# A change to a kernel

A Trainium2 kernel in raw Bass. Each change is traced through the code before it is run; then its result is given, and at the end why.

## The inputs

From the reference program:

~~~python
kernel_name = 'mk_vit_tower_d1_tok_img256_r4_f797e7'
~~~

The reference program's inputs, by name, type and shape:

~~~text
x: float32 [64, 1, 96, 96]
L0_tok_conv_w: float32 [4, 1, 2, 2]
L0_tok_conv_b: float32 [4]
L0_tok_wq: float32 [64, 64]
L0_tok_bq: float32 [64]
L0_tok_wk: float32 [64, 64]
L0_tok_bk: float32 [64]
L0_tok_wv: float32 [64, 64]
L0_tok_bv: float32 [64]
L0_tok_wo: float32 [64, 64]
L0_tok_bo: float32 [64]
L0_attn_nu_log: float32 [64]
L0_attn_theta_log: float32 [64]
L0_attn_gamma_log: float32 [64]
L0_attn_B_re: float32 [64, 64]
L0_attn_B_im: float32 [64, 64]
L0_attn_C_re: float32 [64, 64]
L0_attn_C_im: float32 [64, 64]
L0_ffn_ln1_w: float32 [64]
L0_ffn_ln2_w: float32 [64]
L0_ffn_wq: float32 [64, 64]
L0_ffn_wk: float32 [32, 64]
L0_ffn_wv: float32 [32, 64]
L0_ffn_wo: float32 [64, 64]
L0_ffn_router_w: float32 [8, 64]
L0_ffn_w1: float32 [8, 170, 64]
L0_ffn_w2: float32 [8, 64, 170]
L0_ffn_w3: float32 [8, 170, 64]
~~~

## The kernel

This version passes the check below. Parts that the changes do not touch are left out, as marked.

~~~python
import numpy as np
from contextlib import ExitStack
import concourse.bass as bass
from concourse import mybir
D = 64
S = 144
IMAGES = 64
SIDE = 96
PAIRS = 4
GROUPS = IMAGES // (2 * PAIRS)
ROUNDS = GROUPS // 2
W = PAIRS * S
HW = W // 2
HS = S // 2
QA = 128
QB = S - QA
BANDS = SIDE // 8
CH = 4
NH, NKV, HD = 4, 2, 16
HP = 32
NE, HID = 8, 170
EPS_LN, EPS_RMS = 1e-5, 1e-6
UT = 128 // NE
TILES = -(-HID // UT)
EH = TILES * 128
CHUNKS = 3
CW = 2 * W // CHUNKS
QW = CW // 2
TC = 96
NTC = W // TC
C_ID, C_AVG, C_CEN, C_HM, C_ROPE, C_PRI, C_NEG = 0, 128, 256, 384, 392, 680, 688
C_DUP = C_NEG + S
C_END = C_DUP + 256
def constants():
# ... lines 35 to 45 left out
    c[:, C_ROPE:C_ROPE + S] = np.tile(np.cos(emb).T, (8, 1))
    c[:, C_ROPE + S:C_ROPE + 2 * S] = np.tile(np.sin(emb).T, (8, 1))
# ... lines 48 to 59 left out
NR = 14
(R_WQ, R_WK, R_WO, R_CRE, R_CIM, R_WQ2, R_WK2, R_WV2, R_WO2, R_WO3, R_RT, R_BRE, R_BIM, R_WV) = range(NR)
NV = 9
V_BQ, V_BK, V_BV, V_BO, V_NU, V_TH, V_GA, V_L1, V_L2 = range(NV)
V_CW, V_CB = NV, NV + 4 * CH
V_END = V_CB + CH
def lay_out(a):
# ... lines 67 to 69 left out
        h = slice(64 * p, 64 * p + 64)
        for k, n in ((R_WQ, "L0_tok_wq"), (R_WK, "L0_tok_wk"), (R_WO, "L0_tok_wo"), (R_CRE, "L0_attn_C_re"),
                     (R_CIM, "L0_attn_C_im"), (R_WQ2, "L0_ffn_wq")):
            w[h, k, h] = a[n].T
        for k, n in ((R_BRE, "L0_attn_B_re"), (R_BIM, "L0_attn_B_im"), (R_WV, "L0_tok_wv")):
            w[h, k, h] = a[n]
        for j in range(NH):
            kv, r = j // 2, 64 * p + HD * j
            w[h, R_WK2, r:r + HD] = a["L0_ffn_wk"][HD * kv:HD * kv + HD].T
            r = 64 * p + HP * kv
            w[r:r + HD, (R_WO2, R_WO3)[j % 2], h] = a["L0_ffn_wo"][:, HD * j:HD * j + HD].T
        for kv in range(NKV):
            r = 64 * p + HP * kv
            w[h, R_WV2, r:r + HD] = a["L0_ffn_wv"][HD * kv:HD * kv + HD].T
        w[h, R_RT, NE * p:NE * p + NE] = a["L0_ffn_router_w"].T
    v = np.zeros((128, V_END), f)
    for k, n in enumerate(("tok_bq", "tok_bk", "tok_bv", "tok_bo", "attn_nu_log", "attn_theta_log", "attn_gamma_log",
                           "ffn_ln1_w", "ffn_ln2_w")):
        v[:, k] = np.tile(a["L0_" + n], 2)
    v[:, V_CW:V_CB] = a["L0_tok_conv_w"].reshape(1, -1)
    v[:, V_CB:] = a["L0_tok_conv_b"]
    up = np.zeros((2, NE, TILES * UT, D), f)
    up[:, :, :HID] = a["L0_ffn_w1"], a["L0_ffn_w3"]
    up = up.reshape(2, NE, TILES, UT, D).transpose(0, 4, 2, 1, 3).reshape(2, D, EH)
    down = np.zeros((NE, TILES * UT, D), f)
    down[:, :HID] = a["L0_ffn_w2"].transpose(0, 2, 1)
    down = down.reshape(NE, TILES, UT, D).transpose(0, 2, 1, 3).reshape(128, TILES, D)
    return w, v, np.concatenate([up[0], up[0]]), np.concatenate([up[1], up[1]]), down
def vit_tower(nc, x, small, vectors, up1, up3, down, consts, experts, out):
    fp32, bf16, f32r = mybir.dt.float32, mybir.dt.bfloat16, mybir.dt.float32r
    ALU, ACT, AX = mybir.AluOpType, mybir.ActivationFunctionType, mybir.AxisListType
    PI = float(np.pi)
    ctx = ExitStack()
    with ctx:
        def sb(name, shape, dt=fp32):
            return ctx.enter_context(nc.sbuf_tensor(name, shape, dt))
        class Count:
            def __init__(self, name, per):
                self.sem, self.per = ctx.enter_context(nc.semaphore(name)), per
            def at(self, r, n, st=0):
                return r * (2 * self.per) + st * self.per + n
            def half(self, r, n, h):
                return r * (2 * self.per) + h * (self.per // 2) + n
        def one(name):
            return ctx.enter_context(nc.semaphore(name))
        cst = sb("cst", [128, C_END])
        ident = cst[:, C_ID:C_ID + 128]
        avg = cst[:, C_AVG:C_AVG + 128]
        centre = cst[:, C_CEN:C_CEN + 128]
        rope = cst[:, C_ROPE:C_ROPE + 2 * S].rearrange("q (k s) -> q k s", k=2)
        ident_b = sb("ident_b", [128, 128], bf16)
        neg_b = sb("neg_b", [128, S], bf16)
        wt = sb("wt", [128, NR - 1, 128])
        wvo = sb("wvo", [128, 128])
        q_rot = sb("q_rot", [128, 128])
        k_rot = sb("k_rot", [128, 128])
        w1h, w1l = sb("w1h", [128, EH], f32r), sb("w1l", [128, EH], f32r)
        w3h, w3l = sb("w3h", [128, EH], f32r), sb("w3l", [128, EH], f32r)
        sel = sb("sel", [128, 128], f32r)
        w2t = sb("w2t", [128, TILES, D])
        col = sb("col", [128, V_END])
        cw, cb = col[0:TC, V_CW:V_CB], col[0:TC, V_CB:V_END]
        bq8 = sb("bq8", [128, 1])
        bvo = sb("bvo", [128, 1])
        eps = sb("eps", [128, 3])
        tmp = sb("tmp", [128, 8])
        ang = sb("ang", [128, 8])
        lam = sb("lam", [128, 1])
        gam = sb("gam", [128, 1])
        rot = sb("rot", [128, 3, S])
        rot_cos, rot_sin = rot[:, 0, :], rot[:, 1, :]
        decay = sb("decay", [128, W])
        def both(name, shape, dt=fp32):
            return [sb(f"{name}{st}", shape, dt) for st in range(2)]
        NT = 2 * NTC
        HH = 5
        img = both("img", [TC, 768])
        y = both("y", [TC, CH, 192])
        t4 = both("t4", [128, 4, W])
        km = both("km", [128, 8, W])
        kbd = both("kbd", [128, PAIRS, 2, S])
        h1 = both("h1", [128, W])
        h2 = both("h2", [128, W])
        xl = both("xl", [128, W])
        h3 = both("h3", [128, W])
        q2 = both("q2", [128, W])
        k2 = both("k2", [128, W])
        vt = both("vt", [128, 2 * PAIRS, 128])
        pt = both("pt", [128, 4 * QA])
        ex = both("ex", [128, 2, 3, 4])
        rl, re, rk, rs1, rs2, rt = (both(n, [TC, NT, NE]) for n in ("rl", "re", "rk", "rs1", "rs2", "rt"))
        rm = both("rm", [TC, 6, NT])
        wtok = both("wtok", [TC, NT, 72])
        ot = both("ot", [TC, NTC, 128])
        wrow = both("wrow", [128, 2 * W], f32r)
        xs = both("xs", [128, 2 * W], f32r)
        sg = sb("sg", [128, 2, CW])
        tg = sb("tg", [128, 3, CW])
        hh = sb("hh", [128, HH, CW])
        zin = [t[:, 0:2] for t in km]
        z = [t[:, 2:4] for t in km]
        ab = [t[:, 4:6] for t in km]
        xn = [t[:, 6] for t in km]
        xf = [t[:, 7] for t in km]
        qf = [t[:, 2] for t in km]
        xr = [t[:, :] for t in h1]
        sq = [t[:, 0] for t in t4]
        rstd = [t[:, 1] for t in t4]
        flat = [t[:, 2] for t in t4]
        rms = [t[:, 2] for t in t4]
        pw = [(t[:, 0, 0:4 * QA], t[:, 3, 0:4 * QA]) for t in t4]
        qt = [t[:, 1, 0:4 * QA] for t in t4]
        on = [t[:, 2, 0:2 * S] for t in t4]
        wbs = km[0][:, 0:2, 0:CW]
        kmf = [t[:, :, :].rearrange("q h w -> q (h w)") for t in km]
        up = [kmf[0][:, 0:EH], kmf[0][:, EH:2 * EH]]
        raw = kmf[1][:, 0:3 * 128].rearrange("q (a b) -> q a b", a=3)
        rot_t = kmf[1][:, 3 * 128:3 * 128 + 4 * S].rearrange("q (k s) -> q k s", k=4)
        sel_raw = kmf[1][:, 4 * 128 + 4 * S:5 * 128 + 4 * S]
        PS = ctx.enter_context(nc.psum_tensor("PS", [128, 8, 512], fp32))
        s_col, s_cst, s_raw, s_up, s_down = one("s_col"), one("s_cst"), one("s_raw"), one("s_up"), one("s_down")
        s_tr, s_dch, s_ach, s_pch, s_rot = one("s_tr"), one("s_dch"), one("s_ach"), one("s_pch"), one("s_rot")
        s_gam, s_lin, s_ang, s_sin = one("s_gam"), one("s_lin"), one("s_ang"), one("s_sin")
        s_high, s_dset, s_aset, s_pset, s_pk = one("s_high"), one("s_dset"), one("s_aset"), one("s_pset"), one("s_pk")
        s_img = [one(f"s_img{st}") for st in range(2)]
        s_out = [one(f"s_out{st}") for st in range(2)]
        s_cv0, s_cv, s_ft, s_xe = Count("s_cv0", 4), Count("s_cv", 12), Count("s_ft", 2), Count("s_xe", 2)
        s_xd = Count("s_xd", 2)
        s_q, s_k, s_v, s_qe, s_ke, s_ve = (Count(n, c) for n, c in (
            ("s_q", 1), ("s_k", 1), ("s_v", 1), ("s_qe", 1), ("s_ke", 2), ("s_ve", 1)))
        U1 = 2 * PAIRS
        (s_s1, s_m1, s_e1, s_i1, s_n1, s_t1, s_pt1, s_o1) = (
            Count(n, U1) for n in ("s_s1", "s_m1", "s_e1", "s_i1", "s_n1", "s_t1", "s_pt1", "s_o1"))
        s_h1 = Count("s_h1", PAIRS)
        norms = [{k: Count(f"s_{k}{n}", 2) for k in ("cen", "sq", "var", "ln", "rs", "nx")} for n in range(4)]
        s_b, s_rm, s_ra, s_sc = Count("s_b", 2), Count("s_rm", 4), Count("s_ra", 4), Count("s_sc", 4)
        s_rb, s_rc, s_y, s_h2 = Count("s_rb", 4), Count("s_rc", 4), Count("s_y", 2), Count("s_h2", 2)
        s_q2, s_k2, s_km = Count("s_q2", 2), Count("s_k2", 2), Count("s_km", 2)
        s_rp, s_rq = ([Count(f"{n}_{i}", 2) for i in "qk"] for n in ("s_rp", "s_rq"))
        TURNS = ((0, 0), (0, 1), (1, 0), (0, 2), (1, 1), (0, 3), (1, 2), (1, 3))
        s_kd = Count("s_kd", 6)
        s_v2, s_v2e = Count("s_v2", 1), Count("s_v2e", 1)
        KINDS = 3
        U2 = PAIRS * KINDS
        s_qt = Count("s_qt", 1)
        (s_s2, s_m2, s_e2, s_i2, s_n2, s_t2, s_pt2, s_o2) = (
            Count(n, U2) for n in ("s_s2", "s_m2", "s_e2", "s_i2", "s_n2", "s_t2", "s_pt2", "s_o2"))
        s_on, s_at = Count("s_on", PAIRS), Count("s_at", PAIRS)
        s_h3, s_h23 = Count("s_h3", PAIRS), Count("s_h23", 1)
        TOPK = 17
        s_rt, s_tk, s_re, s_wk = Count("s_rt", 1), Count("s_tk", TOPK), Count("s_re", 1), Count("s_wk", 2)
        s_dup, s_xh, s_xl = Count("s_dup", CHUNKS), Count("s_xh", CHUNKS), Count("s_xl", CHUNKS)
        s_wt, s_wh, s_wl = Count("s_wt", CHUNKS), Count("s_wh", CHUNKS), Count("s_wl", CHUNKS)
        N = 2 * CHUNKS * TILES
        s_wb, s_wbe = Count("s_wb", CHUNKS), Count("s_wbe", CHUNKS)
        s_g, s_u, s_sg, s_tg, s_yo = (Count(n, N // 2) for n in ("s_g", "s_u", "s_sg", "s_tg", "s_yo"))
        s_hd, s_hp = Count("s_hd", N // 3), Count("s_hp", N // 6)
        s_h4, s_ot, s_oe = Count("s_h4", CHUNKS), Count("s_ot", 2), Count("s_oe", 2)
        OUT = ((0, 0, 40), (0, 1, 43), (1, 0, 61), (1, 1, N))
        def halves(st, k):
            return PS[:, 4 * st + k:4 * st + k + 2, 0:HW]
        def quads(ap):
            return ap.rearrange("q (a i s) -> q a i s", a=2, s=S)
        def psum_quads(st, k):
            return halves(st, k).rearrange("q a (i s) -> q a i s", s=S)
        def conv_rows(st, c):
            o = (c % 2) * S
            return PS[:, 4 * st + c // 2, o:o + S].rearrange("q (k i b) -> q k i b", k=3, i=PAIRS)
        def tokens(st, c):
            return xf[st].rearrange("q (i c b k) -> q c k i b", i=PAIRS, c=CH, k=3)[:, c]
        def first(ap):
            return ap.rearrange("q (i s) -> q i s", s=S)[:, :, 0:QA]
        def pair_up(ap):
            return ap.rearrange("q (a w) -> q a w", a=2)
        def per_token(t):
            return t.unsqueeze(1).unsqueeze(1).broadcast_to([128, 2, 2, S])
        def bank(h, k):
            return PS[:, 2 * h + k, 0:HW]
        def piece(t, h):
            return part(t[h // 2], h % 2)
        def pairs(ap):
            return ap.rearrange("q (i s) -> q i s", s=S)
        def two_pairs(ap):
            return ap.rearrange("q k (i s) -> q k i s", s=S)
        def two_banks(h):
            return PS[:, 2 * h:2 * h + 2, 0:HW]
        def two_tables(t):
            return t.unsqueeze(2).broadcast_to([128, 2, 2, S])
        def two_parts(t, k, a):
            return t[:, k:k + 2, a * HW:(a + 1) * HW]
        def pair_ready(r, h):
            return r * (2 * PAIRS) + 2 * (2 * (h % 2) + 1) + h // 2 + 1
        def part(t, a):
            return t[:, a * HW:(a + 1) * HW]
        def last_kind(w):
            return 0 <= w < 2 * U2 and w // 2 % KINDS == KINDS - 1
        W0 = 4
        XROW = 10
        WROW = 20
        LAG = 3
        WB = 8
        def rows_bank(st, q):
            return 5 if st or q else 4
        def on_pool(n):
            return n % 3 == 2
        def hidden(r, n):
            if on_pool(n):
                return s_hp.sem, s_hp.at(r, (n + 1) // 3)
            return s_hd.sem, s_hd.at(r, n + 1 - (n + 1) // 3)
        block = ctx.enter_context(nc.Block())
        @block.sync
        def _(sp):
            xv = x.rearrange("b a h w -> (b a h w)").rearrange("(n r) -> n r", r=768)
            half_rows = IMAGES // 2 * BANDS
            ov = out.rearrange("b s d -> (b s) d")
            half_tok = IMAGES // 2 * S
            def load(r, st):
                for p in range(2):
                    sp.dma_start(img[st][48 * p:48 * p + 48, :],
                                 xv[bass.ds(r * (2 * PAIRS * BANDS) + st * PAIRS * BANDS + p * half_rows, PAIRS * BANDS), :]
                                 ).then_inc(s_img[st], 16)
            def store(r, st):
                for p in range(2):
                    sp.dma_start(ov[bass.ds(r * (2 * W) + st * W + p * half_tok, W), :].rearrange("(c r) d -> r c d", r=TC),
                                 ot[st][:, :, 64 * p:64 * p + 64]).then_inc(s_out[st], 16)
            sp.dma_start(col[:, :], vectors).then_inc(s_col, 16)
            for st in range(2):
                load(0, st)
            sp.dma_start(cst[:, :], consts).then_inc(s_cst, 16)
            sp.dma_start(raw, small[:, R_BRE:NR, :]).then_inc(s_raw, 16)
            sp.dma_start(wt[:, 0:R_BRE, :], small[:, 0:R_BRE, :]).then_inc(s_raw, 16)
            sp.dma_start(sel_raw, experts).then_inc(s_cst, 16)
            for k, m in enumerate((up1, up3)):
                sp.dma_start(up[k], m).then_inc(s_up, 16)
            sp.dma_start(w2t[:, :, :], down).then_inc(s_down, 16)
            with sp.Fori(1, ROUNDS) as r:
# ... lines 306 to 320 left out
        def _(pool):
# ... lines 322 to 330 left out
            def link(ins):
                chain[0] += 1
                ins.then_inc(s_pch, 1)
                pool.wait_ge(s_pch, chain[0])
            G = nc.gpsimd
# ... lines 336 to 390 left out
        def _(act):
            A = nc.scalar.activation
            chain = [0]
            def link(ins):
                chain[0] += 1
                ins.then_inc(s_ach, 1)
                act.wait_ge(s_ach, chain[0])
            def tap0(r, k):
                st, c = k // CH, k % CH
                if c == 0:
                    act.wait_ge(s_img[st], r * 32 + 32)
                A(y[st][:, c, :].rearrange("q (i j) -> q i j", i=4),
                  img[st][:, :].rearrange("q (i a j b) -> q i a j b", i=4, a=2, b=2)[:, :, 0, :, 0], ACT.Identity,
                  bias=cb[:, c:c + 1], scale=cw[:, 4 * c:4 * c + 1]).then_inc(s_cv0.sem, 1)
# ... lines 405 to 419 left out
            for k, high in enumerate((w1h, w3h)):
                A(high[:, :], up[k], ACT.Copy, scale=col[:, V_L2:V_L2 + 1]).then_inc(s_high, 1)
            act.wait_ge(s_pset, 7)
            nc.scalar.preload_act_table_set("natural_log_exp_and_others")
# ... lines 424 to 434 left out
                def attn1_exp(w):
                    st, u = w % 2, w // 2
                    b, p, e = PS[0:HS, 4 * st + u % 2], pw[st][u % 2], ex[st][0:HS, u % 2]
                    act.wait_ge(s_m1.sem, s_m1.at(r, w + 1))
                    if w >= 4:
                        act.wait_ge(s_t1.sem, s_t1.at(r, w - 3))
                        act.wait_ge(s_i1.sem, s_i1.at(r, w - 3))
                    for p_ in range(2):
                        t = slice(p_ * S, (p_ + 1) * S)
                        last = A(p[0:HS, t], b[:, t], ACT.Exp, bias=e[:, 0, p_:p_ + 1], accum_out=e[:, 1, p_:p_ + 1])
                    last.then_inc(s_e1.sem, 1)
                def attn1_out(w):
                    st = w % 2
                    act.wait_ge(s_t1.sem, s_t1.at(r, w + 1))
                    if w >= 2:
                        act.wait_ge(s_o1.sem, s_o1.at(r, w - 1))
                    A(pt[st][0:HS, 0:2 * S], PS[0:HS, 4 * st + 2, 0:2 * S], ACT.Copy).then_inc(s_pt1.sem, 1)
# ... lines 452 to 466 left out
                    def log(m, h, dst, e, scale):
                        act.wait_ge(s["var"].sem, s["var"].half(r, 1, h))
                        A(piece(dst, h), bank(h, 1), ACT.Ln, bias=eps[:, e:e + 1], scale=scale).then_inc(norms[m]["ln"].sem, 1)
                    def root(m, h, dst):
                        act.wait_ge(norms[m]["ln"].sem, norms[m]["ln"].half(r, 1, h))
                        A(piece(dst, h), piece(dst, h), ACT.Exp, scale=-0.5).then_inc(norms[m]["rs"].sem, 1)
# ... lines 473 to 486 left out
                def values_out(st):
                    act.wait_ge(s_v2.sem, s_v2.at(r, 1, st))
                    A(vt[st][:, 0:PAIRS, :].rearrange("q i e -> q (i e)"), PS[:, 4 * st, :], ACT.Copy)
                    A(vt[st][0:QB, PAIRS:, :].rearrange("q i e -> q (i e)"), PS[0:QB, 4 * st + 1, :],
                      ACT.Copy).then_inc(s_v2e.sem, 1)
                def mask_k(hf, st):
                    act.wait_ge(s_rq[1].sem, s_rq[1].at(r, 2, st))
                    h = NH * hf
                    A(first(km[st][:, h]), first(k2[st][:, :]), ACT.Copy, scale=cst[:, C_HM + h:C_HM + h + 1]).then_inc(s_km.sem, 1)
# ... lines 496 to 515 left out
                def attn2_out(w):
                    st, u = w % 2, w // 2
                    act.wait_ge(s_t2.sem, s_t2.at(r, w + 1))
                    if w >= 2:
                        act.wait_ge(s_o2.sem, s_o2.at(r, w - 1))
                    b = PS[:, 4 * st + 2]
                    if u % KINDS < 2:
                        A(pt[st][:, :], b, ACT.Copy).then_inc(s_pt2.sem, 1)
                    else:
                        A(pt[st][:, 0:QA], b[:, 0:QA], ACT.Copy)
                        A(pt[st][0:QB, QA:2 * QA], b[0:QB, QA:2 * QA], ACT.Copy).then_inc(s_pt2.sem, 1)
# ... lines 527 to 533 left out
                def inputs_high(st, q):
                    act.wait_ge(s_dup.sem, s_dup.at(r, q + 1, st))
                    A(xs[st][:, q * CW:(q + 1) * CW], PS[:, 5 if st else 5 + q, 0:CW], ACT.Copy).then_inc(s_xh.sem, 1)
# ... lines 537 to 541 left out
                def tokens_out(st, a):
                    act.wait_ge(s_ot.sem, s_ot.at(r, a + 1, st))
                    act.wait_ge(s_out[st], r * 32 + 1)
                    A(ot[st][:, 3 * a:3 * a + 3, :].rearrange("q c e -> q (c e)"), PS[0:TC, 5, 0:CW], ACT.Copy).then_inc(s_oe.sem, 1)
                def weights_high(st, q):
                    act.wait_ge(s_wt.sem, s_wt.at(r, q + 1, st))
                    A(wrow[st][0:40, q * CW:(q + 1) * CW], PS[0:40, rows_bank(st, q), 0:CW], ACT.Copy).then_inc(s_wh.sem, 1)
                def weights_out(c):
                    act.wait_ge(s_wb.sem, s_wb.at(r, c + 1))
                    if c >= 2:
                        for n in (TILES * (c - 1) - 1, TILES * (c - 1) - 2, TILES * (c - 1) - 3):
                            act.wait_ge(*hidden(r, n))
                    A(wbs[:, c % 2], PS[:, 4, 0:CW], ACT.Copy).then_inc(s_wbe.sem, 1)
                def silu(n):
                    act.wait_ge(s_g.sem, s_g.at(r, n + 1))
                    if n >= 2:
                        act.wait_ge(s_tg.sem, s_tg.at(r, n - 1))
                    A(sg[:, n % 2], PS[:, n % 2, 0:CW], ACT.Silu).then_inc(s_sg.sem, 1)
# ... lines 560 to 582 left out
        def _(dve):
            V = nc.vector
            chain = [0]
            def link(ins):
                chain[0] += 1
                ins.then_inc(s_dch, 1)
                dve.wait_ge(s_dch, chain[0])
            def tap(r, k):
                st, t, c = k // (3 * CH), 1 + k % (3 * CH) // CH, k % CH
                if t == 1:
                    dve.wait_ge(s_cv0.sem, s_cv0.at(r, c + 1, st))
                else:
                    dve.wait_ge(s_cv.sem, s_cv.at(r, CH * (t - 2) + c + 1, st))
                iv = img[st][:, :].rearrange("q (i a j b) -> q i a j b", i=4, a=2, b=2)
                yc = y[st][:, c, :].rearrange("q (i j) -> q i j", i=4)
                V.scalar_tensor_tensor(out=yc, in0=iv[:, :, t // 2, :, t % 2], scalar=cw[:, 4 * c + t:4 * c + t + 1],
                                       in1=yc, op0=ALU.mult, op1=ALU.add).then_inc(s_cv.sem, 1)
# ... lines 600 to 611 left out
            dve.wait_ge(s_raw, 32)
            V.tensor_scalar(bq8[:, :], col[:, V_BQ:V_BQ + 1], D ** -0.5, None, ALU.mult).then_inc(s_dset, 1)
            dve.wait_ge(s_gam, 1)
            for k in range(2):
# ... lines 616 to 620 left out
            for k, dst in ((R_WQ2, q_rot), (R_WK2, k_rot)):
                a = wt[:, k, :].rearrange("q (h r j) -> q h r j", r=2, j=HD // 2)
                b = dst[:, :].rearrange("q (h r j) -> q h r j", r=2, j=HD // 2)
                V.tensor_scalar(b[:, :, 0], a[:, :, 1], -1.0, None, ALU.mult).then_inc(s_dset, 1)
                V.tensor_copy(b[:, :, 1], a[:, :, 0]).then_inc(s_dset, 1)
            dve.wait_ge(s_tr, 2)
            V.tensor_copy(wt[:, R_BRE:R_BIM + 1, :].rearrange("q a b -> q (a b)"), PS[:, 7, 0:256]).then_inc(s_dset, 1)
            V.tensor_copy(wvo[:, :], PS[:, 6, 0:128]).then_inc(s_dset, 1)
            V.tensor_scalar(bvo[:, :], PS[:, 6, 128:129], col[:, V_BO:V_BO + 1], None, ALU.add).then_inc(s_dset, 1)
            for k, (high, low) in enumerate(((w1h, w1l), (w3h, w3l))):
                dve.wait_ge(s_high, k + 1)
                V.scalar_tensor_tensor(out=low[:, :], in0=up[k], scalar=col[:, V_L2:V_L2 + 1], in1=high[:, :].bitcast(fp32),
                                       op0=ALU.mult, op1=ALU.subtract).then_inc(s_dset, 1)
            dve.wait_ge(s_pk, 2)
            with dve.Fori(0, ROUNDS) as r:
# ... lines 636 to 644 left out
                def attn1_max(w):
                    st, u = w % 2, w // 2
                    dve.wait_ge(s_s1.sem, s_s1.at(r, w + 1))
                    if w >= 4:
                        dve.wait_ge(s_e1.sem, s_e1.at(r, w - 3))
                    V.tensor_reduce(ex[st][0:HS, u % 2, 0, 0:2], PS[0:HS, 4 * st + u % 2, 0:2 * S].rearrange("q (p t) -> q p t", p=2),
                                    AX.X, ALU.max, negate=True).then_inc(s_m1.sem, 1)
                def attn1_weights(w):
                    st, u = w % 2, w // 2
                    e = ex[st][0:HS, u % 2]
                    v = pw[st][u % 2][0:HS, 0:2 * S].rearrange("q (p t) -> q p t", p=2)
                    dve.wait_ge(s_e1.sem, s_e1.at(r, w + 1))
                    V.reciprocal(e[:, 2, 0:2], e[:, 1, 0:2]).then_inc(s_i1.sem, 1)
                    dve.wait_ge(s_i1.sem, s_i1.at(r, w + 1))
                    V.tensor_tensor(v, v, e[:, 2, 0:2].unsqueeze(2).broadcast_to([HS, 2, S]), ALU.mult).then_inc(s_n1.sem, 1)
                def attn1_close(w):
                    st, i = w % 2, w // 4
                    dve.wait_ge(s_o1.sem, s_o1.at(r, w + 1))
                    V.tensor_scalar(h1[st][:, i * S:(i + 1) * S], PS[:, 4 * st + 3, 0:S], bvo[:, 0:1], None, ALU.add).then_inc(s_h1.sem, 1)
# ... lines 664 to 672 left out
                def scale(n, dst):
                    s = norms[n]
                    for h in range(4):
                        dve.wait_ge(s["rs"].sem, s["rs"].half(r, 1, h))
                        V.tensor_tensor(piece(dst, h), bank(h, 0) if n < 2 else piece(h3, h), piece(rstd, h), ALU.mult).then_inc(s["nx"].sem, 1)
# ... lines 678 to 698 left out
                def normed(h):
                    for m, src, dst in ((2, rms, xr), (1, rstd, xl)):
                        dve.wait_ge(norms[m]["rs"].sem, norms[m]["rs"].half(r, 1, h))
                        V.tensor_tensor(piece(dst, h), bank(h, 0), piece(src, h), ALU.mult).then_inc(norms[m]["nx"].sem, 1)
                def rotate(n, h):
                    s = (s_q2, s_k2)[n]
                    dve.wait_ge(s.sem, s.half(r, 1, h))
                    V.tensor_tensor(two_pairs(two_parts(t4[h // 2], 2 * n, h % 2)), two_pairs(two_banks(h)), two_tables(rope),
                                    ALU.mult).then_inc(s_rp[n].sem, 1)
# ... lines 708 to 718 left out
                def attn2_max(w):
                    st, u = w % 2, w // 2
                    b, e = PS[:, 4 * st + u % 2], ex[st][:, u % 2]
                    dve.wait_ge(s_s2.sem, s_s2.at(r, w + 1))
                    if w >= 4:
                        dve.wait_ge(s_e2.sem, s_e2.at(r, w - 3))
                    if u % KINDS < 2:
                        V.tensor_reduce(e[:, 0, :], b.rearrange("q (h t) -> q h t", h=NH), AX.X, ALU.max, negate=True).then_inc(s_m2.sem, 1)
                    else:
                        V.tensor_reduce(e[:, 0, 0:1], b[:, 0:S], AX.X, ALU.max, negate=True).then_inc(s_m2.sem, 1)
                def attn2_weights(w):
                    st, u = w % 2, w // 2
                    p, e = pw[st][u % 2], ex[st][:, u % 2]
                    n = NH if u % KINDS < 2 else 1
                    dve.wait_ge(s_e2.sem, s_e2.at(r, w + 1))
                    V.reciprocal(e[:, 2, 0:n], e[:, 1, 0:n]).then_inc(s_i2.sem, 1)
                    dve.wait_ge(s_i2.sem, s_i2.at(r, w + 1))
                    if n > 1:
                        v = p.rearrange("q (h t) -> q h t", h=NH)
                        V.tensor_tensor(v, v, e[:, 2, :].unsqueeze(2).broadcast_to([128, NH, QA]), ALU.mult).then_inc(s_n2.sem, 1)
                    else:
                        V.tensor_scalar(p[:, 0:S], p[:, 0:S], e[:, 2, 0:1], None, ALU.mult).then_inc(s_n2.sem, 1)
                def attn2_values(w):
                    st, i = w % 2, w // 2 // KINDS
                    n = 2 * i + st
                    dve.wait_ge(s_o2.sem, s_o2.at(r, w + 1))
                    if i >= 1:
                        dve.wait_ge(s_at.sem, s_at.at(r, n - 1))
                    V.tensor_copy(on[st], PS[:, 4 * st + 3, 0:2 * S]).then_inc(s_on.sem, 1)
                def residual(w):
                    st, i = w % 2, w // 2 // KINDS
                    dve.wait_ge(s_at.sem, s_at.at(r, 2 * i + st + 1))
                    t = slice(i * S, (i + 1) * S)
                    V.tensor_tensor(h3[st][:, t], xl[st][:, t], PS[:, 4 * st + 3, 2 * S:3 * S], ALU.add).then_inc(s_h3.sem, 1)
# ... lines 753 to 767 left out
                    def wide(k):
                        return rm[st][:, k, :].unsqueeze(2).broadcast_to(full)
                    def before(st, j):
                        if j <= 2:
                            return r * 2 * TOPK + 2 * st + j
                        return r * 2 * TOPK + st * (TOPK - 2) + j + 2
                    l, e, k, m = rl[st][:, :, :], re[st][:, :, :], rk[st][:, :, :], rm[st]
                    first_, second, rest = rs1[st][:, :, :], rs2[st][:, :, :], rt[st][:, :, :]
                    logits = PS[0:TC, 4 * st, 0:NT * NE].rearrange("q (n e) -> q n e", e=NE)
                    if j == 0:
                        dve.wait_ge(s_rt.sem, s_rt.at(r, 1, st))
                    else:
                        dve.wait_ge(s_tk.sem, before(st, j))
                    if j == 0:
                        ins = V.tensor_reduce(m[:, 0, :], logits, AX.X, ALU.max)
                    elif j == 1:
                        ins = V.tensor_tensor(l, logits, wide(0), ALU.subtract)
                    elif j == 2:
                        ins = V.scalar_tensor_tensor(out=k, in0=l, scalar=0.0, in1=pri, op0=ALU.is_ge, op1=ALU.mult)
                    elif j == 3:
                        ins = V.tensor_reduce(m[:, 1, :], k, AX.X, ALU.max)
                    elif j == 4:
                        ins = V.tensor_tensor(first_, k, wide(1), ALU.is_equal)
                    elif j == 5:
                        ins = V.scalar_tensor_tensor(out=rest, in0=first_, scalar=-1e30, in1=l, op0=ALU.mult, op1=ALU.add)
                    elif j == 6:
                        ins = V.tensor_reduce(m[:, 2, :], rest, AX.X, ALU.max)
                    elif j == 7:
                        ins = V.tensor_tensor(k, rest, wide(2), ALU.is_equal)
                    elif j == 8:
                        ins = V.tensor_tensor(k, k, pri, ALU.mult)
                    elif j == 9:
                        ins = V.tensor_reduce(m[:, 3, :], k, AX.X, ALU.max)
                    elif j == 10:
                        ins = V.tensor_tensor(second, k, wide(3), ALU.is_equal)
                    elif j == 11:
                        ins = V.tensor_tensor(first_, first_, second, ALU.add)
                    elif j == 12:
                        dve.wait_ge(s_re.sem, s_re.at(r, 1, st))
                        ins = V.tensor_tensor(rest, e, first_, ALU.mult)
                    elif j == 13:
                        ins = V.tensor_reduce(m[:, 4, :], e, AX.X, ALU.add)
                    elif j == 14:
                        ins = V.tensor_reduce(m[:, 5, :], rest, AX.X, ALU.add)
                    elif j == 15:
                        ins = V.scalar_tensor_tensor(out=m[:, 5, :], in0=m[:, 4, :], scalar=1e-9, in1=m[:, 5, :], op0=ALU.mult, op1=ALU.add)
                    elif j == 16:
                        ins = V.reciprocal(m[:, 5, :], m[:, 5, :])
                    if j < TOPK:
                        ins.then_inc(s_tk.sem, 1)
                    else:
                        for o in (0, 32):
                            V.tensor_tensor(wtok[st][:, :, o:o + NE], rest, wide(5), ALU.mult).then_inc(s_wk.sem, 1)
                for st in range(2):
                    route(st, 0)
                    route(st, 1)
                def inputs_low(st, q):
                    dve.wait_ge(s_xh.sem, s_xh.at(r, q + 1, st))
                    low = xs[st][64:128, q * CW:(q + 1) * CW]
                    V.tensor_tensor(low, PS[64:128, 5 if st else 5 + q, 0:CW], low.bitcast(fp32), ALU.subtract).then_inc(s_xl.sem, 1)
                def weights_low(st, q):
                    dve.wait_ge(s_wh.sem, s_wh.at(r, q + 1, st))
                    low = wrow[st][32:40, q * CW:(q + 1) * CW]
                    V.tensor_tensor(low, PS[32:40, rows_bank(st, q), 0:CW], low.bitcast(fp32), ALU.subtract).then_inc(s_wl.sem, 1)
                def finish(c):
                    st, q = c // CHUNKS, c % CHUNKS
                    t = slice(q * QW, (q + 1) * QW)
                    dve.wait_ge(s_yo.sem, s_yo.at(r, TILES * (c + 1)))
                    if c == 0:
                        dve.wait_ge(s_h23.sem, s_h23.at(r, 2))
                    V.tensor_tensor(h2[st][:, t], h2[st][:, t], PS[:, 6 + c % 2, 0:QW], ALU.add).then_inc(s_h4.sem, 1)
                def gate(n):
                    dve.wait_ge(s_sg.sem, s_sg.at(r, n + 1))
                    dve.wait_ge(s_u.sem, s_u.at(r, n + 1))
                    if n >= 3:
                        dve.wait_ge(*hidden(r, n - 3))
                    V.tensor_tensor(tg[:, n % 3], sg[:, n % 2], PS[:, 2 + n % 2, 0:CW], ALU.mult).then_inc(s_tg.sem, 1)
                def weigh(n):
                    c = n // TILES
                    dve.wait_ge(s_tg.sem, s_tg.at(r, n + 1))
                    dve.wait_ge(s_wbe.sem, s_wbe.at(r, c + 1))
                    if n >= HH:
                        dve.wait_ge(s_yo.sem, s_yo.at(r, n - HH + 1))
                    V.tensor_tensor(hh[:, n % HH], tg[:, n % 3], wbs[:, c % 2], ALU.mult).then_inc(s_hd.sem, 1)
                for j in range(2, TOPK + 1):
                    route(0, j)
                    for q in range(CHUNKS):
                        if j == 7 + 3 * q:
                            inputs_low(0, q)
                gate(0)
                gate(1)
                weights_low(0, 0)
                for n in range(N):
                    if n >= 2:
                        gate(n)
                    if not on_pool(n):
                        weigh(n)
                    if n % TILES == 4 and n > TILES:
                        finish(n // TILES - 1)
                    if n < TOPK - 1:
                        route(1, 2 + n)
                    for q in range(CHUNKS):
                        if q and n == W0 + 3 * q - 2:
                            weights_low(0, q)
                        if n == XROW + 3 * q + 1:
                            inputs_low(1, q)
                        if n == WROW + 3 * q + 1:
                            weights_low(1, q)
                    if n >= N - 9 * CH and n % 3 != 0:
                        tap(r + 1, (n - N + 9 * CH) // 3 * 2 + n % 3 - 1)
                finish(2 * CHUNKS - 1)
        @block.tensor
        def _(pe):
            mm = nc.tensor.matmul
            pe.wait_ge(s_cst, 32)
            pe.wait_ge(s_raw, 32)
            mm(PS[:, 6, 0:128], raw[:, 2, :], wt[:, R_WO, :], start=True, stop=True)
            mm(PS[:, 6, 128:129], wt[:, R_WO, :], col[:, V_BV:V_BV + 1], start=True, stop=True).then_inc(s_tr, 1)
            pe.wait_ge(s_gam, 3)
            for k in range(2):
                last = nc.tensor.transpose(PS[:, 7, k * 128:(k + 1) * 128], raw[:, k, :], ident)
            last.then_inc(s_tr, 1)
            pe.wait_ge(s_dset, 10)
            pe.wait_ge(s_aset, 3)
            pe.wait_ge(s_pset, 7)
            pe.wait_ge(s_pk, 2)
            pe.wait_ge(s_down, 16)
            def product(st, k, w, src, sem):
                for a in range(2):
                    last = mm(PS[:, 4 * st + k + a, 0:HW], w, part(src, a), start=True, stop=True)
                if sem is not None:
                    last.then_inc(sem.sem, 1)
            with pe.Fori(0, ROUNDS) as r:
                for st in range(2):
                    pe.wait_ge(s_cv.sem, s_cv.at(r, 12, st))
                    for c in range(CH):
                        for k in range(3):
                            for p in range(2):
                                o = (c % 2) * 144 + k * 48
                                last = mm(PS[64 * p:64 * p + 64, 4 * st + c // 2, o:o + 48], y[st][:, c, 64 * k:64 * k + 64],
                                          ident[0:TC, 48 * p:48 * p + 48], start=True, stop=True)
                        if c % 2:
                            last.then_inc(s_ft.sem, 1)
                for st in range(2):
                    x_ = s_xd if st else s_xe
                    pe.wait_ge(x_.sem, x_.at(r, CH))
                    product(st, 2, wt[:, R_WQ, :], xf[st], s_q)
                    product(st, 0, wt[:, R_WK, :], xf[st], s_k)
                for st in range(2):
                    pe.wait_ge(s_qe.sem, s_qe.at(r, 1, st))
                    for n in range(2 * PAIRS):
                        last = mm(PS[0:HS, 4 * st + 2 + n // 4, (n % 4) * 128:(n % 4 + 1) * 128], xf[st][:, n * HS:(n + 1) * HS],
                                  wvo[:, :], start=True, stop=True)
                    last.then_inc(s_v.sem, 1)
                def score1(w):
                    st, u = w % 2, w // 2
                    if u == 0:
                        pe.wait_ge(s_ke.sem, s_ke.at(r, 2, st))
                    if u >= 2:
                        pe.wait_ge(s_e1.sem, s_e1.at(r, w - 3))
                    mm(PS[0:HS, 4 * st + u % 2, 0:2 * S], qf[st][:, u * HS:(u + 1) * HS],
                       kbd[st][:, u // 2].rearrange("q p t -> q (p t)"), start=True, stop=True).then_inc(s_s1.sem, 1)
                def turn1(w):
                    st, u = w % 2, w // 2
                    if u == 0:
                        pe.wait_ge(s_ve.sem, s_ve.at(r, 1, st))
                    pe.wait_ge(s_n1.sem, s_n1.at(r, w + 1))
                    if w >= 2:
                        pe.wait_ge(s_pt1.sem, s_pt1.at(r, w - 1))
                    for k in range(4):
                        last = nc.tensor.transpose(PS[0:HS, 4 * st + 2, k * HS:(k + 1) * HS],
                                                   pw[st][u % 2][0:HS, k * HS:(k + 1) * HS], ident[0:HS, 0:HS])
                    last.then_inc(s_t1.sem, 1)
                def value1(w):
                    st, u = w % 2, w // 2
                    i, j = u // 2, u % 2
                    pe.wait_ge(s_pt1.sem, s_pt1.at(r, w + 1))
                    if j == 0 and i >= 1:
                        pe.wait_ge(s_h1.sem, s_h1.at(r, 2 * (i - 1) + st + 1))
                    for th in range(2):
                        for p in range(2):
                            k = 2 * p + th
                            last = mm(PS[64 * p:64 * p + 64, 4 * st + 3, j * HS:(j + 1) * HS], vt[st][0:HS, 2 * i + th, 64 * p:64 * p + 64],
                                      pt[st][0:HS, k * HS:(k + 1) * HS], start=(th == 0), stop=(th == 1))
                    last.then_inc(s_o1.sem, 1)
                for w in range(4):
                    score1(w)
                for w in range(2 * U1 + 1):
                    if w < 2 * U1:
                        turn1(w)
                    if w + 4 < 2 * U1:
                        score1(w + 4)
                    if w >= 1:
                        value1(w - 1)
                def centred(n, src):
                    for h in range(4):
                        if n == 0:
                            pe.wait_ge(s_h1.sem, pair_ready(r, h))
                        else:
                            pe.wait_ge(s_h2.sem, s_h2.half(r, 1, h))
                        mm(bank(h, 0), centre, piece(src, h), start=True, stop=True).then_inc(norms[n]["cen"].sem, 1)
                def var(n):
                    s = norms[n]
                    for h in range(4):
                        pe.wait_ge(s["sq"].sem, s["sq"].half(r, 1, h))
                        mm(bank(h, 1), avg, piece(sq, h), start=True, stop=True).then_inc(s["var"].sem, 1)
                centred(0, h1)
                var(0)
                for h in range(4):
                    pe.wait_ge(norms[0]["nx"].sem, norms[0]["nx"].half(r, 1, h))
                    mm(bank(h, 0), wt[:, R_BRE, :], piece(xn, h), start=True, stop=True)
                    mm(bank(h, 1), wt[:, R_BIM, :], piece(xn, h), start=True, stop=True).then_inc(s_b.sem, 1)
                for h in range(4):
                    st, a = h // 2, h % 2
                    pe.wait_ge(s_rc.sem, s_rc.half(r, 2, h))
                    mm(bank(h, 0), wt[:, R_CRE, :], part(ab[st][:, 0], a), start=True, stop=False)
                    mm(bank(h, 0), wt[:, R_CIM, :], part(ab[st][:, 1], a), start=False, stop=True).then_inc(s_y.sem, 1)
                centred(1, h2)
                var(1)
                def values_in2(st):
                    pe.wait_ge(s_rp[1].sem, s_rp[1].half(r, 1, 2 * st))
                    pe.wait_ge(norms[2]["nx"].sem, norms[2]["nx"].at(r, 2, st))
                    for n, (t0, t1) in enumerate(((0, QA), (QA, S))):
                        for i in range(PAIRS):
                            last = mm(PS[0:t1 - t0, 4 * st + n, i * 128:(i + 1) * 128], xr[st][:, i * S + t0:i * S + t1],
                                      wt[:, R_WV2, :], start=True, stop=True)
                    last.then_inc(s_v2.sem, 1)
                for n, h in TURNS:
                    if n == 0:
                        pe.wait_ge(norms[2]["nx"].sem, norms[2]["nx"].half(r, 1, h))
                        pe.wait_ge(norms[1]["nx"].sem, norms[1]["nx"].half(r, 1, h))
                        mm(bank(h, 0), wt[:, R_WQ2, :], piece(xr, h), start=True, stop=True)
                        mm(bank(h, 1), q_rot[:, :], piece(xr, h), start=True, stop=True).then_inc(s_q2.sem, 1)
                    else:
                        pe.wait_ge(s_rp[0].sem, s_rp[0].half(r, 1, h))
                        mm(bank(h, 0), wt[:, R_WK2, :], piece(xr, h), start=True, stop=True)
                        mm(bank(h, 1), k_rot[:, :], piece(xr, h), start=True, stop=True).then_inc(s_k2.sem, 1)
                    if (n, h) == (1, 2):
# ... lines 1006 to 1034 left out
                        for h in range(NH):
                            last = nc.tensor.transpose(b[:, h * QA:(h + 1) * QA], p[:, h * QA:(h + 1) * QA], ident)
                    else:
                        nc.tensor.transpose(b[:, 0:QA], p[:, 0:QA], ident)
                        last = nc.tensor.transpose(b[0:QB, QA:2 * QA], p[:, QA:S], ident)
                    last.then_inc(s_t2.sem, 1)
                def value2(w):
                    st, u = w % 2, w // 2
                    i, kind = u // KINDS, u % KINDS
                    b = PS[:, 4 * st + 3, 0:2 * S].rearrange("q (r s) -> q r s", r=2)
                    pe.wait_ge(s_pt2.sem, s_pt2.at(r, w + 1))
                    if kind == 0 and i >= 1:
                        pe.wait_ge(s_h3.sem, s_h3.at(r, 2 * (i - 1) + st + 1))
                    for p in range(2):
                        for kv in range(NKV):
                            e = slice(64 * p + HP * kv, 64 * p + HP * kv + HP)
                            if kind == p:
                                last = mm(b[e, :, 0:QA], vt[st][:, i, e], pt[st][:, 2 * QA * kv:2 * QA * (kv + 1)], start=True, stop=True)
                            elif kind == 2:
                                o = 2 * QB * (2 * p + kv)
                                mm(b[e, :, QA:S], vt[st][:, i, e], pt[st][:, o:o + 2 * QB], start=True, stop=False)
                                last = mm(b[e, :, QA:S], vt[st][0:QB, PAIRS + i, e], pt[st][0:QB, QA + o:QA + o + 2 * QB],
                                          start=False, stop=True)
                    last.then_inc(s_o2.sem, 1)
                def project2(w):
                    st, i = w % 2, w // 2 // KINDS
                    pe.wait_ge(s_on.sem, s_on.at(r, 2 * i + st + 1))
                    for j, k in enumerate((R_WO2, R_WO3)):
                        last = mm(PS[:, 4 * st + 3, 2 * S:3 * S], wt[:, k, :], on[st][:, j * S:(j + 1) * S], start=(j == 0),
                                  stop=(j == 1))
                    last.then_inc(s_at.sem, 1)
                for w in range(4):
                    score2(w)
                for w in range(2 * U2 + 2):
                    if w < 2 * U2:
                        turn2(w)
                    if w + 4 < 2 * U2:
                        score2(w + 4)
                    if 1 <= w <= 2 * U2:
                        value2(w - 1)
                    if last_kind(w - 2):
                        project2(w - 2)
                var(3)
                for st in range(2):
                    pe.wait_ge(norms[3]["nx"].sem, norms[3]["nx"].at(r, 2, st))
                    for c in range(NTC):
                        last = mm(PS[0:TC, 4 * st, c * 2 * NE:(c + 1) * 2 * NE], flat[st][:, c * TC:(c + 1) * TC],
                                  wt[:, R_RT, 0:2 * NE], start=True, stop=True)
                    last.then_inc(s_rt.sem, 1)
                def doubled(st, q):
                    if st:
                        if q == 0:
                            pe.wait_ge(s_wl.sem, s_wl.at(r, CHUNKS))
                        else:
                            pe.wait_ge(s_xl.sem, s_xl.at(r, q, st))
                    for p in range(2):
                        last = mm(PS[:, 5 if st else 5 + q, p * QW:(p + 1) * QW], cst[:, C_DUP + 128 * p:C_DUP + 128 * p + 128],
                                  flat[st][:, q * QW:(q + 1) * QW], start=True, stop=True)
                    last.then_inc(s_dup.sem, 1)
                def weights_rows(st, q):
                    pe.wait_ge(s_wk.sem, s_wk.at(r, 2, st))
                    if q > 1 or (st and q):
                        pe.wait_ge(s_wl.sem, s_wl.at(r, q, st))
                    elif st:
                        pe.wait_ge(s_xl.sem, s_xl.at(r, CHUNKS, st))
                    else:
                        pe.wait_ge(s_xl.sem, s_xl.at(r, 1))
                    for p in range(2):
                        for c in range(2):
                            o = p * QW + c * TC
                            last = nc.tensor.transpose(PS[0:72, rows_bank(st, q), o:o + TC], wtok[st][:, (2 * q + c) * 2 + p, :],
                                                       ident[0:TC, 0:TC])
                    last.then_inc(s_wt.sem, 1)
                def broadcast(c):
                    st, q = c // CHUNKS, c % CHUNKS
                    pe.wait_ge(s_wl.sem, s_wl.at(r, q + 1, st))
                    if c:
                        pe.wait_ge(s_wbe.sem, s_wbe.at(r, c))
                    mm(PS[:, 4, 0:CW], sel[:, :], wrow[st][:, q * CW:(q + 1) * CW], start=True, stop=True).then_inc(s_wb.sem, 1)
                def turn_out(st, a):
                    if st + a:
                        pe.wait_ge(s_oe.sem, s_oe.at(r, a, st))
                    else:
                        pe.wait_ge(s_wl.sem, s_wl.at(r, CHUNKS, 1))
                    for c in range(3 * a, 3 * a + 3):
                        pe.wait_ge(s_h4.sem, s_h4.at(r, CHUNKS * st + c // 2 + 1))
                        last = nc.tensor.transpose(PS[0:TC, 5, (c % 3) * 128:(c % 3 + 1) * 128], h2[st][:, c * TC:(c + 1) * TC], ident)
                    last.then_inc(s_ot.sem, 1)
                def first_products(n):
                    c, k = n // TILES, n % TILES
                    st, q = c // CHUNKS, c % CHUNKS
                    e, t = slice(128 * k, 128 * k + 128), slice(q * CW, (q + 1) * CW)
                    g, u = PS[:, n % 2, 0:CW], PS[:, 2 + n % 2, 0:CW]
                    if k == 0:
                        pe.wait_ge(s_xl.sem, s_xl.at(r, q + 1, st))
                    if n >= 2:
                        pe.wait_ge(s_sg.sem, s_sg.at(r, n - 1))
                    mm(g, w1h[:, e], xs[st][:, t], start=True, stop=False)
                    mm(g, w1l[:, e], xs[st][:, t], start=False, stop=True).then_inc(s_g.sem, 1)
                    if n >= 2:
                        pe.wait_ge(s_tg.sem, s_tg.at(r, n - 1))
                    mm(u, w3h[:, e], xs[st][:, t], start=True, stop=False)
                    mm(u, w3l[:, e], xs[st][:, t], start=False, stop=True).then_inc(s_u.sem, 1)
                def second_products(n):
                    c, k = n // TILES, n % TILES
                    pe.wait_ge(*hidden(r, n))
                    if k == 0 and c >= 2:
                        pe.wait_ge(s_h4.sem, s_h4.at(r, c - 1))
                    for p in range(2):
                        last = mm(PS[64 * p:64 * p + 64, 6 + c % 2, 0:QW], w2t[:, k, :], hh[:, n % HH, p * QW:(p + 1) * QW],
                                  start=(k == 0), stop=(k == TILES - 1))
                    last.then_inc(s_yo.sem, 1)
                for q in range(CHUNKS):
                    doubled(0, q)
                pe.wait_ge(s_tk.sem, r * 2 * TOPK + 4)
                first_products(0)
                first_products(1)
                weights_rows(0, 0)
                broadcast(0)
                for n in range(2, N + LAG):
                    if n < N:
                        first_products(n)
                    if n >= LAG:
                        second_products(n - LAG)
                    for q in range(CHUNKS):
                        if q and n == W0 + 3 * q - 3:
                            weights_rows(0, q)
                        if n == XROW + 3 * q:
                            doubled(1, q)
                        if n == WROW + 3 * q:
                            weights_rows(1, q)
                    if n % TILES == WB and n < N - TILES:
                        broadcast(n // TILES + 1)
                    for st, a, after in OUT[:3]:
                        if n == after:
                            turn_out(st, a)
                turn_out(1, 1)
                pe.wait_ge(s_oe.sem, s_oe.at(r, 4))
_INS = ["x", "L0_tok_conv_w", "L0_tok_conv_b", "L0_tok_wq", "L0_tok_bq", "L0_tok_wk", "L0_tok_bk", "L0_tok_wv", "L0_tok_bv",
        "L0_tok_wo", "L0_tok_bo", "L0_attn_nu_log", "L0_attn_theta_log", "L0_attn_gamma_log", "L0_attn_B_re", "L0_attn_B_im",
        "L0_attn_C_re", "L0_attn_C_im", "L0_ffn_ln1_w", "L0_ffn_ln2_w", "L0_ffn_wq", "L0_ffn_wk", "L0_ffn_wv", "L0_ffn_wo",
        "L0_ffn_router_w", "L0_ffn_w1", "L0_ffn_w2", "L0_ffn_w3"]
def kernel(**inputs):
    import numpy as _np
    import concourse.bacc as _bacc
    from concourse import mybir as _mybir
    from concourse.bass_utils import run_bass_kernel_spmd as _run
    nc = _bacc.Bacc("TRN2", target_bir_lowering=False, num_devices=1)
    arrays, args = {}, []
    c, s = constants()
    names = ("small", "vectors", "up1", "up3", "down")
    packed = zip(names, lay_out({n: _np.asarray(inputs[n]) for n in _INS}))
    for name, a in [("x", inputs["x"]), *packed, ("consts", c), ("experts", s)]:
        a = _np.ascontiguousarray(a)
        arrays[f"in_{name}_dram"] = a
        args.append(nc.dram_tensor(f"in_{name}_dram", a.shape, _mybir.dt.from_np(a.dtype), kind="ExternalInput").ap())
    args.append(nc.dram_tensor("out_0_dram", (IMAGES, S, D), _mybir.dt.float32, kind="ExternalOutput").ap())
    vit_tower(nc, *args)
    r = _run(nc, [arrays], core_ids=[0])
    return r.results[0]["out_0_dram"]
~~~

## The check

Each version is built for the chip and then run in the instruction-level simulator with its race detector on. The run must end, and the outputs must be finite and agree with the reference within bounds. A version can fail by a data race, a semaphore race, a deadlock, NaN or inf, wrong values, a read of memory that it has not written, or a refusal by the build. The simulator fills memory that was never written with NaN and refuses most reads of bytes that still belong to an earlier tile.

## Change 1, to the kernel above

~~~diff
--- before.py
+++ after.py
@@ -182,7 +182,7 @@
         on = [t[:, 2, 0:2 * S] for t in t4]
         wbs = km[0][:, 0:2, 0:CW]
         kmf = [t[:, :, :].rearrange("q h w -> q (h w)") for t in km]
-        up = [kmf[0][:, 0:EH], kmf[0][:, EH:2 * EH]]
+        up = [t[:, 3 * W:3 * W + EH] for t in kmf]
         raw = kmf[1][:, 0:3 * 128].rearrange("q (a b) -> q a b", a=3)
         rot_t = kmf[1][:, 3 * 128:3 * 128 + 4 * S].rearrange("q (k s) -> q k s", k=4)
         sel_raw = kmf[1][:, 4 * 128 + 4 * S:5 * 128 + 4 * S]
@@ -887,7 +887,7 @@
             for k in range(2):
                 last = nc.tensor.transpose(PS[:, 7, k * 128:(k + 1) * 128], raw[:, k, :], ident)
             last.then_inc(s_tr, 1)
-            pe.wait_ge(s_dset, 10)
+            pe.wait_ge(s_dset, 8)
             pe.wait_ge(s_aset, 3)
             pe.wait_ge(s_pset, 7)
             pe.wait_ge(s_pk, 2)
@@ -1147,6 +1147,7 @@
                 for q in range(CHUNKS):
                     doubled(0, q)
                 pe.wait_ge(s_tk.sem, r * 2 * TOPK + 4)
+                pe.wait_ge(s_dset, 10)
                 first_products(0)
                 first_products(1)
                 weights_rows(0, 0)
~~~

### Trace

1. Hunks in order.
   - `up` moves from two consecutive runs in `kmf[0]` to one run per stream, columns `3 * W` to `3 * W + EH` of `km0` and `km1`.
   - The PE wait before its loop drops from `s_dset` 10 to 8.
   - A PE wait `s_dset` 10 is added inside the loop, before `first_products(0)`.

2. Bounds. W = 4·144 = 576, UT = 16, TILES = ceil(170/16) = 11, EH = 1408. The new run is columns 1728 to 3136 of 8·576 = 4608. It fits, has the same shape [128, 1408] as `up1`/`up3`, and starts on an fp32 boundary. No allocation grows.

3. Does `up[1]` hit the other setup scratch in `km1`? `raw` is 0–384, `rot_t` 384–960, `sel_raw` 1088–1216. All lie below 1728. The two `s_up` DMAs therefore write bytes disjoint from those of the `s_raw` and `s_cst` DMAs. Closed by these offsets.

4. Which loop views share the new run? Slots of 576: slot 3 is 1728–2304, slot 4 is 2304–2880, and slot 5 begins at 2880, with 256 columns used. The views are `z` (slots 2–3) and `ab` (slots 4–5), and later `km` itself. `qf` is slot 2 (1152–1728), `xn` slot 6 and `xf` slot 7 (from 4032); none of these meets `up`. The old `up[0]`, columns 0–1408, covered part of slot 2, and the old `up[1]` ran through it.

5. What does `s_dset` 8 mean? Printed DVE increments: `bq8` 1; the q_rot/k_rot loop 2–5; the `wt` B copy 6; `wvo` 7; `bvo` 8; `w1l` 9; `w3l` 10. The total equals the old constant 10. The block after `dve.wait_ge(s_gam, 1)` is partly left out; PE's wait for `s_gam` 3 is separate. All printed increments come from DVE, so value 8 is reached by the first eight.

6. Does PE read or overwrite anything too early on entry with 8? Banks 6 and 7 hold setup results; their DVE readers are increments 6, 7 and 8, so both are free. `wt[:, R_BRE]`, `wvo`, `q_rot` and `k_rot` are finished by 8. The waits on `s_aset`, `s_pset`, `s_pk` and `s_down` remain. `w1l` and `w3l` are pending, and `w1h` and `w3h` can be too.

7. Who reads the pending tensors? Only `first_products`: `mm(g, w1l[:, e], ...)` and `mm(u, w3l[:, e], ...)`, with `w1h` and `w3h`. The new wait stands directly before `first_products(0)`. DVE reaches 9 and 10 only after `dve.wait_ge(s_high, k + 1)`, so value 10 also covers the ACT writes of both high parts. In rounds after 0 the wait is already met. Closed.

8. Can the new run be overwritten while DVE still computes `low` from it? PE may now start round 0 meanwhile.
   - First trips: the transposed image goes to `xf`, then the q product to `qf`. Those are slots 7 and 2, not the run. `attn1_max` is in the DVE loop body, after both `low` instructions in program order.
   - The Trainium skill's TensorE page gives VectorE a strict FIFO queue. `score1(4)` waits `s_e1`, which follows `s_m1` from DVE.
   - `centred(0, h1)` waits `s_h1`, which is incremented by `attn1_close` on DVE, much later.
   - `z` and `ab` come after `s_b`, itself behind `norms[0]["nx"]`, which DVE writes in `scale`. `mask_k` comes later still.

   The exact writers of `z` and `ab` are left out, but their source products exist only after those DVE increments.

9. Is DVE's own order enough without a wait on 10? A reader finishing after a later instruction's increment would be the danger. The increments sit on DVE engine instructions many semaphore round trips later, and the PSUM page states that engine-attached updates fire on completion. With the strict FIFO, the reads of `up` precede them. The ACT reads of `up` precede through `s_high`.

10. Does `qf[1]` meet `sel_raw` (1152–1216) earlier now? Its reader is left out; the waits on `s_aset` 3, `s_pset` 7 and `s_pk` 2 before PE's loop are unchanged, and the DVE instructions of increments 9 and 10, for which PE no longer waits there, name only `up`, `col`, the high parts and `w1l` and `w3l`. No printed line opens a conflict.

11. Deadlock? DVE 9 and 10 need `s_high`, which needs the ACT copies and the `s_up` DMAs. No printed dependency of these is on PE's loop, so starting PE early and holding it later forms no cycle. `first_products` also lies after work that already requires DVE in its loop, so the wait rarely blocks.

12. Legality: the DVE `low` inputs both start at partition 0, and matmul operands are unchanged.

13. Forecast: pass. The riskiest access is the reuse of slots 3–5 of `km` after `up`; it is closed by the chain `attn1_close` → `s_h1` → `centred(0, h1)` → `scale`. The low weights are closed by the added `s_dset` 10 wait. The remaining doubt is in left-out setup lines.

Verdict before the run: it passes the check (chance of passing: 88 in 100).

### Result

The version passed the check.

## Why change 1 passed

A near version failed with a data race:

~~~text
RaceCondition: Single-core race (core 0)
WRITE(km0) without proper synchronization with prior op READ(km0) which is DVE instruction #47, but this WRITE is only synchronized with DVE instructions through #46.
Prior Instruction I-1663 : DVE TensorScalarPtr wait:S[s_high]>=1 out=[dt.float32r@w1l_set:[[1408, 128], [1, 1408]]] in=[dt.float32@km0_set:[[4608, 128], [1, 1408]], dt.float32@col_set+8:[[29, 128], [1, 1]], dt.float32@w1h_set:[[1408, 128], [1, 1408]]] op0=AluOpType.mult reverse0=False op1=AluOpType.subtract reverse1=False apply_transpose=False is_tensor_scalar_addr=False is_scalar_tensor_tensor=True is_tensor_tensor_scan=False negate_second_output=False  update:S[s_dset]++1
[cut]
~~~

From that version to this one:

~~~diff
--- before.py
+++ after.py
@@ -183,5 +183,5 @@
         wbs = km[0][:, 0:2, 0:CW]
         kmf = [t[:, :, :].rearrange("q h w -> q (h w)") for t in km]
-        up = [kmf[0][:, 0:EH], kmf[0][:, EH:2 * EH]]
+        up = [t[:, 3 * W:3 * W + EH] for t in kmf]
         raw = kmf[1][:, 0:3 * 128].rearrange("q (a b) -> q a b", a=3)
         rot_t = kmf[1][:, 3 * 128:3 * 128 + 4 * S].rearrange("q (k s) -> q k s", k=4)
~~~

The place most exposed is the early start: with `pe.wait_ge(s_dset, 8)` the PE enters its loop while DVE still reads `up` for `w1l` and `w3l`. What keeps this safe is `up = [t[:, 3 * W:3 * W + EH] for t in kmf]`: columns 1728 to 3136, slots 3 to 5 of `km0` and `km1`. The first writes in the loop to `km`, slot 7 (`xf`) and slot 2 (`qf`), miss that run. `z` and `ab` do use it, but the printed products feeding them follow `s_h1` and `norms[0]["nx"]`, which DVE raises inside its loop, after both reads.

The near version kept `kmf[0][:, 0:EH]` and `kmf[0][:, EH:2 * EH]`, that is columns 0 to 2816 of `km0`. `qf[0]` is 1152 to 1728, across the boundary of the two halves at 1408. The message names the DVE read for `w1l` (input `km0`, output `w1l_set`, instruction #47) and a write to `km0` synchronized only through #46, which agrees with a wait of 8 that precedes the ninth increment. The writing instruction is cut; likely it is the `qf[0]` evacuation, whose line is left out.

The rule, from the message: a write must be ordered after the earlier read's completion. The added `pe.wait_ge(s_dset, 10)` covers the matmul reads of `w1l` and `w3l`; its removal is not run.

The trace in hindsight. Step 8, with the slot map of step 4, decided it: the early writes miss `up`, and the later ones follow DVE work. Step 4 is loose in "the old `up[1]` ran through it": `up[1]` was 1408 to 2816, so it held only 1408 to 1728 of slot 2, and `up[0]` held 1152 to 1408. Step 4's list also omits `zin` (slots 0 and 1), harmlessly. Steps 8 and 10 rested in part on left-out writers of `z`, `ab` and `qf` and on the left-out reader of `sel_raw`. The result settles their ordering for the simulator's run, and the doubt about setup lines there; it settles nothing about the chip.

To carry over. When a setup wait is lowered so that a loop starts before scratch reads finish, list every loop view aliasing that scratch by column range, and find for each overlapping write the semaphore chain that follows the last scratch read.
